# A change to a kernel

A Trainium2 kernel in raw Bass for eight cores. Each change is traced through the code before it is run; then its result is given, and at the end why.

## The inputs

From the reference program:

~~~python
kernel_name = 'mk_recurrent_d1_jaxref_1024_2a0748'
def setup_inputs(seed: int = 0):
    np.random.seed(seed)
    _w = jnp.asarray
    def _L0_attn_setup():
        import math
        import jax, jax.numpy as jnp
        import numpy as np
        NUM_HEADS = 8
        ATTN_STD = np.array([1.0, 2.0, 4.0, 8.0, 1.0, 2.0, 4.0, 8.0], dtype=np.float32)
        ATTN_OFFSET = np.array([-1.0, -2.0, -4.0, -8.0, -1.0, -2.0, -4.0, -8.0], dtype=np.float32)
        def _gaussian_attn_weights(qlen, dtype):
            stds = jnp.asarray(ATTN_STD, dtype=dtype)[:, None, None]
            offs = jnp.asarray(ATTN_OFFSET, dtype=dtype)[:, None, None]
            q = jnp.arange(qlen, dtype=dtype)[None, :, None]
            k = jnp.arange(qlen, dtype=dtype)[None, None, :]
            dist = k - q - offs
            inv_norm = 1.0 / (stds * math.sqrt(2.0 * math.pi))
            return inv_norm * jnp.exp(-0.5 * (dist / stds) ** 2)
        key = jax.random.key(seed)
        k1, k2, k3 = jax.random.split(key, 3)
        B, L, D = (2, 2048, 1024)
        values = jax.random.normal(k1, (B, L, D), dtype=jnp.float32)
        input_weights = 0.02 * jax.random.normal(k2, (D, D), dtype=jnp.float32)
        output_weight = 0.02 * jax.random.normal(k3, (D, D), dtype=jnp.float32)
        return {'values': values, 'input_weights': input_weights, 'output_weight': output_weight}
    _L0_attn_in = _L0_attn_setup()
    def _L0_ffn_setup():
        import jax, jax.numpy as jnp
        import numpy as np
        NUM_EXPERTS = 8
        HIDDEN = 1024
        FFN = 4096
        BATCH = 2
        SEQ = 2048
        key = jax.random.key(seed)
        k_x, k_g, k_u, k_d = jax.random.split(key, 4)
        scale_in = 1.0 / np.sqrt(HIDDEN)
        scale_mid = 1.0 / np.sqrt(FFN)
        return {'hidden_states': jax.random.normal(k_x, (BATCH, SEQ, HIDDEN), dtype=jnp.float32), 'Wg': jax.random.normal(k_g, (NUM_EXPERTS, HIDDEN, FFN), dtype=jnp.float32) * scale_in, 'Wu': jax.random.normal(k_u, (NUM_EXPERTS, HIDDEN, FFN), dtype=jnp.float32) * scale_in, 'Wd': jax.random.normal(k_d, (NUM_EXPERTS, FFN, HIDDEN), dtype=jnp.float32) * scale_mid}
    _L0_ffn_in = _L0_ffn_setup()
    _d = {
        "L0_attn_values": _L0_attn_in["values"],
        "L0_attn_input_weights": _L0_attn_in["input_weights"],
        "L0_attn_output_weight": _L0_attn_in["output_weight"],
        "L0_ffn_Wg": _L0_ffn_in["Wg"],
        "L0_ffn_Wu": _L0_ffn_in["Wu"],
        "L0_ffn_Wd": _L0_ffn_in["Wd"],
    }
    _x0 = _d["L0_attn_values"]
    _d["L0_attn_values"] = jax.random.normal(jax.random.fold_in(jax.random.key(seed), 1), (2, 8192, 1024), dtype=_x0.dtype)
    del _x0
    return _d
~~~

## The kernel

This version passes the check below.

~~~python
import numpy as np
from contextlib import ExitStack
import concourse.bass as bass
import concourse.mybir as mybir
from concourse.bass_utils import run_bass_kernel_spmd
F32 = mybir.dt.float32
F16 = mybir.dt.float16
BF16 = mybir.dt.bfloat16
I32 = mybir.dt.int32
AF = mybir.ActivationFunctionType
ALU = mybir.AluOpType
D = 1024
JC = 8
F = 4096
E = 8
R = 2048
HALO = 128
NT = (R + 2 * HALO) // 128
NM = R // 128
QB = 4
NH = 8
NS = 4
LO = [14, 28, 54, 108]
HI = [144, 160, 190, 252]
PW = [LO[s] + HI[s] for s in range(NS)]
PO = [sum(PW[:s]) for s in range(NS)]
A11, A12, A22, S1, S2, S3, S4 = range(7)
B11, B21, B22, T3, T1, T2, T4 = range(7)
PRODUCTS = [("a", A11, B11, True), ("c", S3, T3, True), ("a", S2, T2, False), ("b", A12, B21, True),
            ("a", S1, T1, False), ("c", A22, T4, False), ("a", S4, B22, False)]
C_BLOCKS = ((0, 0), (1, 1), (1, 0))
GPC = 4
NP = 2
NG = E * F // 256
NQ = NG // GPC
LAST = NP * NG + 2 * NP * NQ - 1
NGU = 4
NHS = GPC + 1
UNITS = []
for _c in range(NP * NQ):
    UNITS.append(("U", _c // NQ, _c % NQ, 0))
    if _c:
        UNITS += [("D", (_c - 1) // NQ, (_c - 1) % NQ, _j) for _j in range(2)]
    UNITS += [("U", _c // NQ, _c % NQ, _g) for _g in range(1, GPC)]
UNITS += [("D", NP - 1, NQ - 1, _j) for _j in range(2)]
AT = {_u: _k for _k, _u in enumerate(UNITS)}
N_U, N_AF, N_PL = [0], [0], [0]
for _u in UNITS:
    N_U.append(N_U[-1] + (_u[0] == "U"))
    N_AF.append(N_AF[-1] + (1 if _u[0] == "U" else 2))
    N_PL.append(N_PL[-1] + (3 if _u[0] == "U" else 6))
FINALS = []
_k = AT["D", 0, NQ - 1, 1]
for _f, (_after, _who, _send) in enumerate([(_k, "V", _k + 1), (_k, "V", _k + 1), (_k + 1, "V", _k + 2),
                                            (_k + 1, "G", _k + 1), (_k + 2, "G", _k + 2), (_k + 3, "G", _k + 3),
                                            (_k + 4, "G", _k + 4), (_k + 4, "V", _k + 4)]):
    FINALS.append((0, 2 * (_f // 4) + _f % 2 + 4 * (_f % 4 // 2), AT["D", 0, NQ - 1, _f // 4], _after, _who, _send))
_k = AT["D", NP - 1, NQ - 1, 1]
for _f, _who in enumerate(["VG", "VG", "VG", "VG", "VG", "VP", "VP", "VP"]):
    FINALS.append((1, 2 * (_f // 4) + _f % 2 + 4 * (_f % 4 // 2), AT["D", 1, NQ - 1, _f // 4], _k, _who, None))
F1 = 8
N_FV = [2 * sum("V" in t[4] for t in FINALS[:_f + 1]) for _f in range(16)]
N_FG = [2 * sum("G" in t[4] for t in FINALS[:_f + 1]) for _f in range(16)]
FB = [0, 1, 0, 1, 0, 1, 2, 3, 4, 5, 0, 1, 2, 3, 4, 5]
V_ORDER = [("T", 0), ("T", 1), ("V", 0, 0, 0), ("T", 2), ("V", 1, 0, 0), ("V", 2, 0, 0)]
V_ORDER += [("V", _i, 0, 1) for _i in range(3)] + [("V", _i, 1, 0) for _i in range(3)]
V_ORDER += [("T", 3), ("V", 3, 0, None)] + [("V", _i, 1, 1) for _i in range(3)]
V_ORDER += [("T", 4), ("V", 3, 1, None), ("T", 5)]
for _i in range(4, NT):
    V_ORDER.append(("V", _i, 0, None))
    if _i + 2 < NT:
        V_ORDER.append(("T", _i + 2))
    V_ORDER.append(("V", _i, 1, None))
V_BANK, V_FREE = {}, {}
_last = [_t[1:3] for _t in V_ORDER if _t[0] == "V" and _t[3] != 0]
for _t in V_ORDER:
    if _t[0] == "V" and _t[1:3] not in V_BANK:
        _n = len(V_BANK)
        V_FREE[_t[1:3]] = _last.index(list(V_BANK)[_n - 6]) + 1 if _n >= 6 else 0
        V_BANK[_t[1:3]] = _n % 6
class Mem:
    pass
def group(unit):
    return unit[1] * NG + unit[2] * GPC + unit[3]
def chunk(unit):
    return unit[1] * NQ + unit[2]
def finals_after(k, who):
    return [f for f, t in enumerate(FINALS) if t[3] == k and who in t[4]]
def att_cols(qb, h, kt):
    s = h % NS
    k0 = 128 * kt - 512 * qb
    a, b = max(0, k0 - LO[s]), min(512, k0 + HI[s])
    return a, b, PO[s] + a - (k0 - LO[s])
def pool_program(nc, m):
    g = nc.gpsimd
    g.dma_start(m.wiT[:, 0, :, :], m.wi_h[0]).then_inc(m.s_wi[0], 16)
    g.memset(m.ident[:, :], 0.0).then_inc(m.s_const, 1)
    g.wait_ge(m.s_const, 1)
    g.affine_select(out=m.ident[:, :], in_=m.ident[:, :], compare_op=ALU.not_equal, fill=1.0, base=0,
                    pattern=[[-1, 128]], channel_multiplier=1).then_inc(m.s_const, 1)
    g.memset(m.eps_c[:, :], 1e-5).then_inc(m.s_const, 1)
    g.iota(m.io_i[:, :], pattern=[[-1, PW[3]]], base=LO[3], channel_multiplier=1).then_inc(m.s_io, 1)
    g.wait_ge(m.s_io, 1)
    g.tensor_copy(m.io_f[:, :], m.io_i[:, :]).then_inc(m.s_io, 1)
    for iq in range(1, 4):
        g.wait_ge(m.s_x[iq - 1], 16)
        g.dma_start(m.wiT[:, iq, :, :], m.wi_h[iq]).then_inc(m.s_wi[iq], 16)
    g.wait_ge(m.s_xn, NT - 1)
    g.dma_start(m.woT[:, :, :], m.wo_h[:, :, :]).then_inc(m.s_wo, 16)
    def load_gu(n):
        g.dma_start(m.gu_raw(n), m.wgu_h[n % NG]).then_inc(m.s_gu[n % NGU], 16)
    def load_wd(n):
        for r in (T3, B11, B22, B21):
            g.dma_start(m.wd(r), m.wd_h[n % NQ, r]).then_inc(m.s_wd[r], 16)
    g.wait_ge(m.s_xn, NT)
    g.wait_ge(m.s_tp, NT)
    load_gu(0)
    load_gu(1)
    g.wait_ge(m.s_v, 2 * NT)
    load_wd(0)
    g.wait_ge(m.s_s, NM)
    load_gu(2)
    load_gu(3)
    def final_product(f):
        t = FINALS[f][1]
        g.wait_ge(m.s_fl[m.place(f)], m.landed(f))
        for dh in range(2):
            cols = slice(512 * dh, 512 * (dh + 1))
            y = m.g_sb[:, t, cols]
            g.wait_ge(m.s_fs, 2 * f + dh + 1)
            g.tensor_tensor(y, y, m.sf(f)[:, cols], op=ALU.mult).then_inc(m.s_fg, 1)
    def send(f):
        ps, t, _, _, who, _ = FINALS[f]
        r0 = 1024 * ps + 128 * t
        if f == 0:
            g.wait_ge(m.s_pre, 16 * 8)
        if who == "G":
            g.wait_ge(m.s_fg, N_FG[f])
        else:
            g.wait_ge(m.s_fv, N_FV[f])
        g.dma_start(m.out_h[r0:r0 + 128, :], m.g_sb[:, t, :], accum_op=ALU.add).then_inc(m.s_out[f % 4], 16)
    def final_sum(f):
        t = FINALS[f][1]
        g.wait_ge(m.s_fl[m.place(f)], m.landed(f))
        for dh in range(2):
            cols = slice(512 * dh, 512 * (dh + 1))
            y = m.g_sb[:, t, cols]
            g.wait_ge(m.s_fv, N_FV[f] - 1 + dh)
            g.tensor_tensor(y, y, m.xf(f)[:, cols], op=ALU.add).then_inc(m.s_fg, 1)
    for k, unit in enumerate(UNITS):
        if unit[0] == "U":
            n = group(unit)
            if n == 2:
                for b in range(4):
                    g.wait_ge(m.s_sst[b], 16 * (NM // 4))
            for i, (blk, tg, tu) in enumerate(((A11, 0, 1), (A22, 2, 3), (S3, 4, 5))):
                g.wait_ge(m.s_sl, 4 * N_U[k] + i + 1)
                g.wait_ge(m.s_c, 6 * k + 2 * i + 2)
                g.tensor_tensor(m.H(blk, n), m.tmp[:, tg, :], m.tmp[:, tu, :], op=ALU.mult).then_inc(m.s_pl, 1)
            if n + NGU < NP * NG:
                g.wait_ge(m.s_pr, 14 * (k + 1))
                load_gu(n + NGU)
        else:
            first = unit[2] == 0
            if first and unit[1]:
                for b in range(4):
                    g.wait_ge(m.s_out[b], 16 * (unit[3] + 1))
            for i, (th, dh) in enumerate(C_BLOCKS):
                for x in range(2):
                    y = m.g_sb[:, 4 * th + 2 * unit[3] + x, 512 * dh:512 * (dh + 1)]
                    if k == LAST:
                        g.wait_ge(m.s_sn, 6 * k + 2 * i + x + 1)
                    else:
                        g.wait_ge(m.s_c, 6 * k + 2 * i + x + 1)
                    if first:
                        g.tensor_copy(y, m.tmp[:, 2 * i + x, :]).then_inc(m.s_pl, 1)
                    else:
                        g.tensor_tensor(y, y, m.tmp[:, 2 * i + x, :], op=ALU.add).then_inc(m.s_pl, 1)
            if unit[3] == 1 and chunk(unit) + 1 < NP * NQ:
                g.wait_ge(m.s_pr, 14 * (k + 1))
                load_wd(chunk(unit) + 1)
        for f, t in enumerate(FINALS):
            if t[3] == k and t[4] == "G":
                final_product(f)
            elif t[3] == k and t[4] == "VG":
                final_sum(f)
            if t[5] == k:
                send(f)
def sync_program(nc, m):
    s = nc.sync
    for i in range(NT):
        if i >= 4:
            s.wait_ge(m.s_xn, i - 3)
        s.dma_start(m.x_t[:, i % 4, :], m.x_h[128 * i:128 * (i + 1), :]).then_inc(m.s_x[i % 4], 16)
    for t in range(NM):
        s.wait_ge(m.s_se, t + 1)
        s.dma_start(m.s_h[128 * t:128 * (t + 1), :], m.s_st(t)).then_inc(m.s_sst[t % 4], 16)
    for b in range(4):
        s.wait_ge(m.s_sst[b], 16 * (NM // 4))
    for t in range(8):
        s.wait_ge(m.s_pr, 14 * (20 + 4 * t))
        s.dma_start(m.out_h[128 * t:128 * (t + 1), :],
                    m.x_h[HALO + 128 * t:HALO + 128 * (t + 1), :]).then_inc(m.s_pre, 16)
    s.wait_ge(m.s_pr, 14 * (AT["U", 0, NQ - 1, GPC - 1] + 1))
    for f in range(16):
        r0 = 1024 * FINALS[f][0] + 128 * FINALS[f][1]
        if 4 <= f < F1:
            s.wait_ge(m.s_out[f - 4], 16)
        elif f == F1:
            for b in range(4):
                s.wait_ge(m.s_out[b], 32)
        elif f >= F1 + 2:
            s.wait_ge(m.s_pr, 14 * (AT["U", NP - 1, NQ - 1, min(f - F1 - 2, GPC - 1)] + 1))
        s.dma_start(m.sf(f), m.s_h[r0:r0 + 128, :]).then_inc(m.s_fl[m.place(f)], 16)
        if f >= F1:
            s.dma_start(m.xf(f), m.x_h[HALO + r0:HALO + r0 + 128, :]).then_inc(m.s_fl[m.place(f)], 16)
    def store(f, halves):
        ps, t, _, _, who, _ = FINALS[f]
        r0 = 1024 * ps + 128 * t
        for i in range(halves):
            cols = slice(D // halves * i, D // halves * (i + 1))
            if "G" in who:
                s.wait_ge(m.s_fg, N_FG[f] - (halves - 1 - i))
            else:
                s.wait_ge(m.s_fv, N_FV[f] - (halves - 1 - i))
            s.dma_start(m.out_h[r0:r0 + 128, cols], m.g_sb[:, t, cols]).then_inc(m.s_out[4], 16)
    for f, halves in ((8, 1), (9, 1), (10, 1), (11, 1), (13, 1), (12, 2), (14, 2), (15, 2)):
        store(f, halves)
    for b in range(4):
        s.wait_ge(m.s_out[b], 32)
    s.wait_ge(m.s_out[4], 16 * 11)
def act_program(nc, m):
    a = nc.scalar
    def table(s):
        std = float(2 ** s)
        inv_norm = 1.0 / (std * np.sqrt(2.0 * np.pi))
        o = LO[3] - LO[s]
        if s == 0:
            a.wait_ge(m.s_io, 2)
        else:
            a.wait_ge(m.s_pt, 3 * s)
        a.activation(m.ptmp[:, 0:PW[s]], m.io_f[:, o:o + PW[s]], AF.Square,
                     bias=1.0, scale=1.0 / std).then_inc(m.s_pt, 1)
        a.wait_ge(m.s_pt, 3 * s + 1)
        a.activation(m.ptmp[:, 0:PW[s]], m.ptmp[:, 0:PW[s]], AF.Exp, scale=-0.5).then_inc(m.s_pt, 1)
        a.wait_ge(m.s_pt, 3 * s + 2)
        a.mul(m.ptab[:, PO[s]:PO[s] + PW[s]], m.ptmp[:, 0:PW[s]], inv_norm).then_inc(m.s_pt, 1)
    def sqrt(i):
        a.wait_ge(m.s_ag, i + 1)
        a.activation(m.st(i)[:, 2:3], m.st(i)[:, 1:2], AF.Sqrt,
                     bias=m.eps_c[:, 0:1], scale=1.0).then_inc(m.s_sq, 1)
    a.wait_ge(m.s_const, 3)
    a.activation(m.ptmp[:, 0:1], m.eps_c[:, 0:1], AF.Sqrt)
    n_sq, v = 0, 0
    for item in V_ORDER:
        if item[0] == "T":
            i = item[1]
            while n_sq < min(NT, i + 2):
                sqrt(n_sq)
                n_sq += 1
            a.wait_ge(m.s_tp, i + 1)
            a.activation(m.xT_tile(i), m.bank_16(6 + i % 2).rearrange("p (a f) -> p a f", a=JC),
                         AF.Copy).then_inc(m.s_xT, 1)
            if i == NT - 1:
                table(0)
                table(1)
        elif item[3] != 0:
            _, i, ih, _ = item
            a.wait_ge(m.s_v, v + 1)
            a.activation(m.vtok(i)[:, 512 * ih:512 * (ih + 1)], m.bank(V_BANK[i, ih]), AF.Copy).then_inc(m.s_vt, 1)
            v += 1
            if (i, ih) == (NT - 2, 1):
                table(2)
    table(3)
    for b in range(0, NH * QB, 2):
        h, qb = b % NH, b // NH
        a.wait_ge(m.s_at, b + 1)
        a.activation(m.attT[:, h, 512 * qb:512 * (qb + 1)], m.bank(b % 4), AF.Copy).then_inc(m.s_ae[0], 1)
    for t in range(NM):
        a.wait_ge(m.s_s, t + 1)
        if t >= 4:
            a.wait_ge(m.s_sst[t % 4], 16 * (t // 4))
        a.activation(m.s_st(t), m.bank(4 + 2 * (t % 2), 1024), AF.Copy).then_inc(m.s_se, 1)
    def final_silu(f, dh):
        t, k = FINALS[f][1], FINALS[f][2]
        x, i = t % 2, [[0, None], [2, 1]][t // 4][dh]
        if i is None:
            a.wait_ge(m.s_af, N_AF[k] + x + 1)
        elif k == LAST:
            a.wait_ge(m.s_c, 6 * k + 2 * i + x + 1)
        else:
            a.wait_ge(m.s_pl, N_PL[k] + 2 * i + x + 1)
        y = m.g_sb[:, t, 512 * dh:512 * (dh + 1)]
        if f < F1:
            a.activation(y, y, AF.Silu).then_inc(m.s_fs, 1)
            return
        q = 2 * (f - F1) + dh
        users = [r for r in range(q) if FB[r] == FB[q]]
        if users:
            a.wait_ge(m.s_fv, N_FV[F1 - 1] + users[-1] + 1)
        elif FB[q] >= 2:
            a.wait_ge(m.s_c, 6 * LAST + (2 if FB[q] < 4 else 6))
        a.activation(m.fb(q), y, AF.Silu).then_inc(m.s_fs, 1)
    for k, unit in enumerate(UNITS):
        if k == LAST:
            a.wait_ge(m.s_af, N_AF[k])
            final_silu(F1, 0)
            final_silu(F1, 1)
        for i, bank in enumerate((m.a, m.c, m.a)):
            for x in range(2):
                if k:
                    step = i + 1 if UNITS[k - 1][0] == "U" else 2 * i + x + 1
                    a.wait_ge(m.s_pl, N_PL[k - 1] + step)
                    if 2 * i + x == 2 and UNITS[k - 1][0] == "U":
                        a.wait_ge(m.s_af, N_AF[k])
                a.wait_ge(m.s_pr, 14 * k + 2 * i + x + 1)
                a.activation(m.tmp[:, 2 * i + x, :], bank(k, x), AF.Copy).then_inc(m.s_sn, 1)
            if k == LAST and i < 2:
                final_silu(F1 + 1, i)
        if unit[0] == "U":
            for i in range(3):
                a.wait_ge(m.s_c, 6 * k + 2 * i + 1)
                a.activation(m.tmp[:, 2 * i, :], m.tmp[:, 2 * i, :], AF.Silu).then_inc(m.s_sl, 1)
            a.wait_ge(m.s_pr, 14 * k + 13)
            a.wait_ge(m.s_pl, N_PL[k] + 2)
            a.activation(m.tmp[:, 2, :], m.a(k, 0), AF.Silu).then_inc(m.s_sl, 1)
        for f, t in enumerate(FINALS):
            if t[3] == k and f not in (F1, F1 + 1):
                final_silu(f, 0)
                final_silu(f, 1)
def dve_program(nc, m):
    v = nc.vector
    def stats(i):
        v.wait_ge(m.s_x[i % 4], 16 * (i // 4 + 1))
        v.bn_stats(m.st(i)[:, 4:10], m.x_t[:, i % 4, 0:512]).then_inc(m.s_bn, 1)
        v.bn_stats(m.st(i)[:, 10:16], m.x_t[:, i % 4, 512:1024]).then_inc(m.s_bn, 1)
        v.wait_ge(m.s_bn, 2 * i + 2)
        v.bn_aggr(m.st(i)[:, 0:2], m.st(i)[:, 4:16]).then_inc(m.s_ag, 1)
    for i in range(NT):
        if i < 7:
            stats(i)
        if 6 <= i < NT - 1:
            stats(i + 1)
        v.wait_ge(m.s_sq, i + 1)
        v.reciprocal(m.st(i)[:, 3:4], m.st(i)[:, 2:3]).then_inc(m.s_rc, 1)
        v.wait_ge(m.s_rc, i + 1)
        if i >= 2:
            v.wait_ge(m.s_tp, i - 1)
        v.tensor_scalar(m.xn_b[:, i % 2, :], m.x_t[:, i % 4, :], m.st(i)[:, 0:1], m.st(i)[:, 3:4],
                        op0=ALU.subtract, op1=ALU.mult).then_inc(m.s_xn, 1)
    for b in range(1, NH * QB, 2):
        h, qb = b % NH, b // NH
        v.wait_ge(m.s_at, b + 1)
        v.tensor_copy(m.attT[:, h, 512 * qb:512 * (qb + 1)], m.bank(b % 4)).then_inc(m.s_ae[1], 1)
    def x_sum(r, ps):
        a21 = m.xT[:, ps, 0:4, 512:1024]
        if r == S1:
            v.tensor_tensor(m.X(S1, ps), a21, m.X(A22, ps), op=ALU.add).then_inc(m.s_xs, 1)
        elif r == S3:
            v.wait_ge(m.s_xs, 4 * ps + 1)
            v.tensor_tensor(m.X(S3, ps), m.X(A11, ps), a21, op=ALU.subtract).then_inc(m.s_xs, 1)
        elif r == S2:
            v.wait_ge(m.s_xs, 4 * ps + 1)
            v.tensor_tensor(m.X(S2, ps), m.X(S1, ps), m.X(A11, ps), op=ALU.subtract).then_inc(m.s_xs, 1)
        else:
            v.wait_ge(m.s_xs, 4 * ps + 3)
            v.tensor_tensor(m.X(S4, ps), m.X(A12, ps), m.X(S2, ps), op=ALU.subtract).then_inc(m.s_xs, 1)
    def gu_sums(n):
        w = lambda r: m.gu_sb[:, n % NGU, 1024 * r:1024 * (r + 1)]
        v.wait_ge(m.s_gu[n % NGU], 16 * (n // NGU + 1))
        v.tensor_tensor(w(T1), w(T3), w(B11), op=ALU.subtract).then_inc(m.s_cg, 1)
        v.wait_ge(m.s_cg, 4 * n + 1)
        v.tensor_tensor(w(T3), w(B22), w(T3), op=ALU.subtract).then_inc(m.s_cg, 1)
        v.tensor_tensor(w(T2), w(B22), w(T1), op=ALU.subtract).then_inc(m.s_cg, 1)
        v.wait_ge(m.s_cg, 4 * n + 3)
        v.tensor_tensor(w(T4), w(B21), w(T2), op=ALU.subtract).then_inc(m.s_cg, 1)
    def wd_sums(n, half):
        if half == 0:
            for r in (T3, B11, B22, B21):
                v.wait_ge(m.s_wd[r], 16 * (n + 1))
            v.tensor_tensor(m.wd(T1), m.wd(T3), m.wd(B11), op=ALU.subtract).then_inc(m.s_cw, 1)
            v.wait_ge(m.s_cw, 4 * n + 1)
            v.tensor_tensor(m.wd(T3), m.wd(B22), m.wd(T3), op=ALU.subtract).then_inc(m.s_cw, 1)
        else:
            v.tensor_tensor(m.wd(T2), m.wd(B22), m.wd(T1), op=ALU.subtract).then_inc(m.s_cw, 1)
            v.wait_ge(m.s_cw, 4 * n + 3)
            v.tensor_tensor(m.wd(T4), m.wd(B21), m.wd(T2), op=ALU.subtract).then_inc(m.s_cw, 1)
    v.wait_ge(m.s_at, NH * QB)
    for r in (S1, S3, S2, S4):
        x_sum(r, 0)
    gu_sums(0)
    gu_sums(1)
    def final_sums(f):
        t, who = FINALS[f][1], FINALS[f][4]
        v.wait_ge(m.s_fl[m.place(f)], m.landed(f))
        col = [slice(0, 512), slice(512, 1024)]
        y = [m.g_sb[:, t, c] for c in col]
        g = y if f < F1 else [m.fb(2 * (f - F1) + dh) for dh in range(2)]
        for dh in range(2):
            v.wait_ge(m.s_fs, 2 * f + dh + 1)
            if who == "VP":
                v.tensor_tensor(g[dh], g[dh], m.sf(f)[:, col[dh]], op=ALU.mult).then_inc(m.s_fx, 1)
            else:
                v.tensor_tensor(y[dh], g[dh], m.sf(f)[:, col[dh]], op=ALU.mult).then_inc(m.s_fv, 1)
        if who == "VP":
            n = 2 * sum(u[4] == "VP" for u in FINALS[:f])
            for dh in range(2):
                v.wait_ge(m.s_fx, n + dh + 1)
                v.tensor_tensor(y[dh], g[dh], m.xf(f)[:, col[dh]], op=ALU.add).then_inc(m.s_fv, 1)
    for k, unit in enumerate(UNITS):
        if k == LAST:
            final_sums(F1)
            final_sums(F1 + 1)
        if unit == ("U", NP - 1, NQ - 1, GPC - 1):
            wd_sums(chunk(unit), 1)
        turn = unit == ("U", 0, NQ - 1, GPC - 1)
        for i, bank in enumerate((m.b, m.a, m.c)):
            for x in range(2):
                if k < LAST:
                    t = m.tmp[:, 2 * i + x, :]
                    v.wait_ge(m.s_sn, 6 * k + 2 * i + x + 1)
                else:
                    th, dh = C_BLOCKS[i]
                    t = m.g_sb[:, 4 * th + 2 * unit[3] + x, 512 * dh:512 * (dh + 1)]
                    v.wait_ge(m.s_pl, N_PL[k] + 2 * i + x + 1)
                v.wait_ge(m.s_pr, 14 * k + 7 + 2 * i + x)
                v.tensor_tensor(t, t, bank(k, x), op=ALU.add).then_inc(m.s_c, 1)
            if turn:
                v.wait_ge(m.s_pr, 14 * k + 10)
                x_sum((S1, S3, S2)[i], 1)
        if turn:
            v.wait_ge(m.s_pr, 14 * (k + 1))
            x_sum(S4, 1)
        if unit[0] == "U":
            n = group(unit)
            if n == 2:
                for b in range(4):
                    v.wait_ge(m.s_sst[b], 16 * (NM // 4))
            nu = N_U[k]
            v.wait_ge(m.s_sl, 4 * nu + 4)
            v.wait_ge(m.s_pr, 14 * k + 14)
            v.tensor_tensor(m.H(A12, n), m.tmp[:, 2, :], m.a(k, 1), op=ALU.mult).then_inc(m.s_af, 1)
            v.wait_ge(m.s_pl, N_PL[k] + 3)
            v.tensor_tensor(m.H(S1, n), m.H(S3, n), m.H(A22, n), op=ALU.add).then_inc(m.s_hc, 1)
            v.wait_ge(m.s_hc, 4 * nu + 1)
            v.tensor_tensor(m.H(S3, n), m.H(A11, n), m.H(S3, n), op=ALU.subtract).then_inc(m.s_hc, 1)
            v.tensor_tensor(m.H(S2, n), m.H(S1, n), m.H(A11, n), op=ALU.subtract).then_inc(m.s_hc, 1)
            v.wait_ge(m.s_hc, 4 * nu + 3)
            v.wait_ge(m.s_af, N_AF[k + 1])
            v.tensor_tensor(m.H(S4, n), m.H(A12, n), m.H(S2, n), op=ALU.subtract).then_inc(m.s_hc, 1)
            if n + 2 < NP * NG:
                gu_sums(n + 2)
            if unit[3] == 2 or unit[3] == 3 and chunk(unit) + 1 < NP * NQ:
                wd_sums(chunk(unit), unit[3] - 2)
        else:
            if unit[2] == 0 and unit[1]:
                for b in range(4):
                    v.wait_ge(m.s_out[b], 16 * (unit[3] + 1))
            for x in range(2):
                y = m.g_sb[:, 2 * unit[3] + x, 512:1024]
                v.wait_ge(m.s_pr, 14 * k + 13 + x)
                if unit[2] == 0:
                    v.tensor_copy(y, m.a(k, x)).then_inc(m.s_af, 1)
                else:
                    v.tensor_tensor(y, y, m.a(k, x), op=ALU.add).then_inc(m.s_af, 1)
        for f in finals_after(k, "V"):
            if f not in (F1, F1 + 1):
                final_sums(f)
def pe_program(nc, m):
    p = nc.tensor
    for item in V_ORDER:
        if item[0] == "T":
            i = item[1]
            if i == 0:
                p.wait_ge(m.s_const, 2)
            p.wait_ge(m.s_xn, i + 1)
            if i >= 2:
                p.wait_ge(m.s_xT, i - 1)
            tb = m.bank_16(6 + i % 2)
            for jc in range(JC):
                inst = p.transpose(tb[:, 128 * jc:128 * (jc + 1)],
                                   m.xn_b[:, i % 2, 128 * jc:128 * (jc + 1)], m.ident[:, :])
            inst.then_inc(m.s_tp, 1)
        else:
            _, i, ih, part = item
            p.wait_ge(m.s_xT, i + 1)
            for iq in (2 * ih, 2 * ih + 1):
                if part in (None, iq - 2 * ih):
                    p.wait_ge(m.s_wi[iq], 16)
            if V_FREE[i, ih] and part != 1:
                p.wait_ge(m.s_vt, V_FREE[i, ih])
            out = m.bank(V_BANK[i, ih]).rearrange("p (q f) -> p q f", q=2)
            for jc in range(JC):
                if part is None:
                    inst = p.matmul(out, m.xT_tile(i)[:, jc, :], m.wiT[:, 2 * ih:2 * ih + 2, jc, :],
                                    start=(jc == 0), stop=(jc == JC - 1))
                else:
                    inst = p.matmul(out[:, part, :], m.xT_tile(i)[:, jc, :], m.wiT[:, 2 * ih + part, jc, :],
                                    start=(jc == 0), stop=(jc == JC - 1), skip_group_check=True)
            if part != 0:
                inst.then_inc(m.s_v, 1)
    p.wait_ge(m.s_vt, 2 * NT)
    for b in range(NH * QB):
        h, qb = b % NH, b // NH
        if b >= 4:
            p.wait_ge(m.s_ae[b % 2], (b - 4) // 2 + 1)
        if b < NS:
            p.wait_ge(m.s_pt, 3 * (b + 1))
        kts = range(4 * qb - 1, 4 * qb + 5)
        for kt in kts:
            c0, c1, o = att_cols(qb, h, kt)
            inst = p.matmul(m.bank(b % 4)[:, c0:c1], m.vtok(kt + 1)[:, 128 * h:128 * (h + 1)],
                            m.ptab[:, o:o + c1 - c0], start=(kt == kts[0]), stop=(kt == kts[-1]),
                            skip_group_check=True)
        inst.then_inc(m.s_at, 1)
    p.wait_ge(m.s_wo, 16)
    for t in range(NM):
        if t % 4 == 0:
            p.wait_ge(m.s_ae[0], 4 * (t // 4 + 1))
            p.wait_ge(m.s_ae[1], 4 * (t // 4 + 1))
        if t >= 2:
            p.wait_ge(m.s_se, t - 1)
        for ih in range(2):
            for jc in range(JC):
                inst = p.matmul(m.bank(4 + 2 * (t % 2) + ih), m.attT[:, jc, 128 * t:128 * (t + 1)],
                                m.woT[:, jc, 512 * ih:512 * (ih + 1)],
                                start=(jc == 0), stop=(jc == JC - 1))
        inst.then_inc(m.s_s, 1)
    for k, unit in enumerate(UNITS):
        if unit[0] == "U":
            p.wait_ge(m.s_cg, 4 * (group(unit) + 1))
        else:
            p.wait_ge(m.s_cw, 4 * (chunk(unit) + 1))
            u = AT["U", unit[1], unit[2], GPC - 1]
        for i, (where, ra, rb, start) in enumerate(PRODUCTS):
            for x in range(2):
                if unit[0] == "U" and ra >= S1:
                    p.wait_ge(m.s_xs, 4 * unit[1] + {S1: 1, S3: 2, S2: 3, S4: 4}[ra])
                elif unit[0] == "D" and ra >= S1:
                    p.wait_ge(m.s_hc, 4 * N_U[u] + {S1: 1, S3: 2, S2: 3, S4: 4}[ra])
                elif unit[0] == "D" and ra == A12:
                    p.wait_ge(m.s_af, N_AF[u + 1])
                elif unit[0] == "D":
                    p.wait_ge(m.s_pl, N_PL[u] + {A11: 1, A22: 2}[ra])
                if i == 0 and k >= 2:
                    if UNITS[k - 2][0] == "D":
                        p.wait_ge(m.s_af, N_AF[k - 2] + x + 1)
                    elif x == 0:
                        p.wait_ge(m.s_sl, 4 * N_U[k - 2] + 4)
                    else:
                        p.wait_ge(m.s_af, N_AF[k - 1])
                elif i == 1 and k == 0:
                    p.wait_ge(m.s_se, NM)
                elif i == 1:
                    p.wait_ge(m.s_c, 6 * (k - 1) + 5 + x)
                elif i == 2:
                    p.wait_ge(m.s_sn, 6 * k + 1 + x)
                elif i == 3 and k:
                    p.wait_ge(m.s_c, 6 * (k - 1) + 1 + x)
                elif i == 4:
                    p.wait_ge(m.s_sn, 6 * k + 5 + x)
                elif i == 5:
                    p.wait_ge(m.s_sn, 6 * k + 3 + x)
                elif i == 6:
                    p.wait_ge(m.s_c, 6 * k + 3 + x)
                out = (m.a if where == "a" else m.b if where == "b" else m.c)(k, x)
                for kt in range(4):
                    if unit[0] == "U":
                        n = group(unit)
                        lhs = m.gu(n, rb, x, kt)
                        rhs = m.X(ra, unit[1])[:, kt, :]
                    else:
                        j = 2 * unit[3] + x
                        lhs = m.H(ra, GPC * chunk(unit) + kt)[:, 128 * j:128 * (j + 1)]
                        rhs = m.wd(rb)[:, 512 * kt:512 * (kt + 1)]
                    inst = p.matmul(out, lhs, rhs, start=(start and kt == 0), stop=(kt == 3),
                                    skip_group_check=True)
                inst.then_inc(m.s_pr, 1)
def build_program():
    nc = bass.Bass("TRN2", target_bir_lowering=False)
    m = Mem()
    m.x_h = nc.dram_tensor("x", [NT * 128, D], F32, kind="ExternalInput")
    m.wi_h = nc.dram_tensor("wiT", [4, 128, JC, 256], F32, kind="ExternalInput")
    m.wo_h = nc.dram_tensor("woT", [128, JC, D], F32, kind="ExternalInput")
    m.wgu_h = nc.dram_tensor("wgu", [NG, 128, 4 * 1024], F32, kind="ExternalInput")
    m.wd_h = nc.dram_tensor("wd", [NQ, 4, 128, 2048], F32, kind="ExternalInput")
    m.out_h = nc.dram_tensor("out", [R, D], F32, kind="ExternalOutput")
    m.s_h = nc.dram_tensor("s_spill", [R, D], F32, kind="Internal")
    with ExitStack() as es:
        def sbuf(name, shape, dt):
            return es.enter_context(nc.sbuf_tensor(name, shape, dt))
        def sem(name):
            return es.enter_context(nc.semaphore(name))
        m.xT = sbuf("xnT", [128, NP, JC, 1024], F16)
        xs = sbuf("x_sums", [128, 3, 4, 512], F16)
        x_at = {S1: 0, S2: 1, S4: 2}
        def x_op(r, ps):
            if r in x_at:
                return xs[:, x_at[r], :, :]
            k0 = 4 if r in (A12, A22) else 0
            c0 = 0 if r in (A11, A12) else 512
            return m.xT[:, ps, k0:k0 + 4, c0:c0 + 512]
        m.X = x_op
        m.g_sb = sbuf("g_sb", [128, 8, D], F32)
        h_sb = sbuf("h_sb", [128, NHS, 7, 512], BF16)
        m.H = lambda r, n: h_sb[:, n % NHS, r, :]
        wd_sb = sbuf("wd_sb", [128, 7, 2048], BF16)
        m.wd = lambda r: wd_sb[:, r, :]
        m.gu_sb = sbuf("gu_sb", [128, NGU, 7 * 1024], BF16)
        m.gu_raw = lambda n: m.gu_sb[:, n % NGU, 0:4096]
        m.gu = lambda n, r, x, kt: m.gu_sb[:, n % NGU, 1024 * r + 512 * x + 128 * kt:
                                           1024 * r + 512 * x + 128 * kt + 128]
        m.tmp = sbuf("tmp", [128, 6, 512], F32)
        stat = sbuf("stat", [128, 4, 16], F32)
        m.st = lambda i: stat[:, i % 4, :]
        m.ident = sbuf("ident", [128, 128], F16)
        m.eps_c = sbuf("eps_c", [128, 1], F32)
        m.attT = m.g_sb[:, :, :].rearrange("p a b -> p (a b)").bitcast(BF16).rearrange("p (a f) -> p a f", a=JC)
        h_flat = h_sb[:, :, :, :].rearrange("p a b c -> p (a b c)")
        wd_flat = wd_sb[:, :, :].rearrange("p a b -> p (a b)")
        m.wiT = wd_flat[:, 0:8192].rearrange("p (q a f) -> p q a f", q=4, a=JC)
        m.vtok = lambda i: h_flat[:, D * i:D * (i + 1)] if i < 15 else wd_flat[:, 8192 + D * (i - 15):8192 + D * (i - 14)]
        s_st = h_flat[:, 7168:15360].bitcast(F32)
        m.s_st = lambda t: s_st[:, D * (t % 4):D * (t % 4) + D]
        gu_flat = m.gu_sb[:, :, :].rearrange("p a b -> p (a b)")
        m.x_t = gu_flat[:, 0:8192].bitcast(F32).rearrange("p (a f) -> p a f", a=4)
        m.xn_b = gu_flat[:, 8192:10240].bitcast(F16).rearrange("p (a f) -> p a f", a=2)
        m.woT = gu_flat[:, 14336:22528].rearrange("p (a f) -> p a f", a=JC)
        xs_flat = xs[:, :, :, :].rearrange("p a b c -> p (a b c)")
        xTh = xs_flat[:, 0:2048].rearrange("p (a b c) -> p a b c", a=2, b=JC)
        m.ptab = xs_flat[:, 2048:2048 + sum(PW)].bitcast(BF16)
        pt_w = xs_flat[:, 3072:3072 + 6 * PW[3]].bitcast(F32)
        m.io_f, m.ptmp = pt_w[:, 0:PW[3]], pt_w[:, PW[3]:2 * PW[3]]
        m.io_i = pt_w[:, 2 * PW[3]:3 * PW[3]].bitcast(I32)
        m.xT_tile = lambda i: (m.xT[:, (i - 1) // 8, :, 128 * ((i - 1) % 8):128 * ((i - 1) % 8) + 128]
                               if 0 < i < NT - 1 else xTh[:, 0 if i == 0 else 1, :, :])
        fin = m.xT[:, :, :, :].rearrange("p s a b -> p (s a b)").bitcast(F32)
        def final_at(f, xs01):
            if f < F1:
                return fin[:, D * (f % 4):D * (f % 4) + D]
            if f in (8, 9, 14, 15):
                o = 2048 * {8: 0, 9: 1, 14: 2, 15: 3}[f] + D * xs01
                return fin[:, o:o + D]
            slot = (NP * NG + f - F1 - 2 - GPC) % NGU
            return m.gu_sb[:, slot, 2048 * xs01:2048 * xs01 + 2048].bitcast(F32)
        m.place = lambda f: f % 4 if f < F1 else f - 4
        m.landed = lambda f: 16 * (f // 4 + 1) if f < F1 else 32
        m.sf = lambda f: final_at(f, 0)
        m.xf = lambda f: final_at(f, 1)
        psum = es.enter_context(nc.psum_tensor("psum", [128, 4096], F32))
        psum_16 = psum[:, :].bitcast(F16)
        m.bank = lambda i, w=512: psum[:, 512 * i:512 * i + w]
        m.bank_16 = lambda i: psum_16[:, 1024 * i:1024 * (i + 1)]
        m.a = lambda k, x: m.bank(2 * (k % 2) + x)
        m.b = lambda k, x: m.bank(4 + x)
        m.c = lambda k, x: m.bank(6 + x)
        m.fb = lambda q: m.bank(FB[q] + 2 if FB[q] >= 2 else 2 * ((LAST + 1) % 2) + FB[q])
        m.s_const, m.s_io, m.s_pt = sem("s_const"), sem("s_io"), sem("s_pt")
        m.s_x = [sem(f"s_x{i}") for i in range(4)]
        m.s_bn, m.s_ag, m.s_sq, m.s_rc = sem("s_bn"), sem("s_ag"), sem("s_sq"), sem("s_rc")
        m.s_xn, m.s_tp, m.s_xT = sem("s_xn"), sem("s_tp"), sem("s_xT")
        m.s_wi, m.s_wo = [sem(f"s_wi{i}") for i in range(4)], sem("s_wo")
        m.s_v, m.s_vt = sem("s_v"), sem("s_vt")
        m.s_at, m.s_ae = sem("s_at"), [sem("s_ae0"), sem("s_ae1")]
        m.s_s, m.s_se = sem("s_s"), sem("s_se")
        m.s_sst = [sem(f"s_sst{i}") for i in range(4)]
        m.s_gu = [sem(f"s_gu{i}") for i in range(NGU)]
        m.s_wd = [sem(f"s_wd{i}") for i in range(4)]
        m.s_xs, m.s_cg, m.s_cw = sem("s_xs"), sem("s_cg"), sem("s_cw")
        m.s_pr = sem("s_pr")
        m.s_sn, m.s_c = sem("s_sn"), sem("s_c")
        m.s_sl, m.s_pl = sem("s_sl"), sem("s_pl")
        m.s_af, m.s_hc = sem("s_af"), sem("s_hc")
        m.s_fs, m.s_fx, m.s_fv, m.s_fg, m.s_pre = sem("s_fs"), sem("s_fx"), sem("s_fv"), sem("s_fg"), sem("s_pre")
        m.s_fl = [sem(f"s_fl{i}") for i in range(12)]
        m.s_out = [sem(f"s_out{i}") for i in range(5)]
        pool_program(nc, m)
        sync_program(nc, m)
        act_program(nc, m)
        dve_program(nc, m)
        pe_program(nc, m)
    nc.finalize()
    return nc
def kernel(L0_attn_values, L0_attn_input_weights, L0_attn_output_weight,
           L0_ffn_Wg, L0_ffn_Wu, L0_ffn_Wd):
    x = np.asarray(L0_attn_values, dtype=np.float32)
    wi = np.asarray(L0_attn_input_weights, dtype=np.float32)
    wo = np.asarray(L0_attn_output_weight, dtype=np.float32)
    wg = np.asarray(L0_ffn_Wg, dtype=np.float32)
    wu = np.asarray(L0_ffn_Wu, dtype=np.float32)
    wd = np.asarray(L0_ffn_Wd, dtype=np.float32)
    B, L, _ = x.shape
    wiT = np.ascontiguousarray(wi.T.reshape(JC, 128, 4, 256).transpose(2, 1, 0, 3))
    woT = np.ascontiguousarray(wo.T.reshape(JC, 128, D).transpose(1, 0, 2))
    wgu = np.empty((E, 16, 128, 4, 2, 4, 128), dtype=np.float32)
    for x01, w in enumerate((wg, wu)):
        w7 = w.reshape(E, 2, 4, 128, 16, 2, 128)
        for r, (rh, ch) in enumerate(((0, 0), (1, 0), (1, 1), (0, 1))):
            wgu[:, :, :, r, x01] = w7[:, rh, :, :, :, ch, :].transpose(0, 3, 2, 1, 4)
    wdp = np.empty((E, 4, 4, 128, 4, 512), dtype=np.float32)
    w7 = wd.reshape(E, 4, 4, 2, 128, 2, 512)
    for r, (rh, ch) in enumerate(((0, 0), (1, 0), (1, 1), (0, 1))):
        wdp[:, :, r] = w7[:, :, :, rh, :, ch, :].transpose(0, 1, 3, 2, 4)
    nc = build_program()
    in_maps = []
    for c in range(8):
        b, s0 = c // 4, (c % 4) * R
        xp = np.zeros((NT * 128, D), dtype=np.float32)
        lo, hi = max(0, s0 - HALO), min(L, s0 + R + HALO)
        xp[lo - (s0 - HALO):hi - (s0 - HALO)] = x[b, lo:hi]
        in_maps.append({"x": xp, "wiT": wiT, "woT": woT, "wgu": wgu.reshape(NG, 128, 4096),
                        "wd": wdp.reshape(NQ, 4, 128, 2048)})
    res = run_bass_kernel_spmd(nc, in_maps, core_ids=list(range(8)))
    out = np.empty((B, L, D), dtype=np.float32)
    for c in range(8):
        b, s0 = c // 4, (c % 4) * R
        out[b, s0:s0 + R] = res.results[c]["out"]
    return out
~~~

## The check

Each version is built for the chip and then run in the instruction-level simulator with its race detector on. The run must end, and the outputs must be finite and agree with the reference within bounds. A version can fail by a data race, a semaphore race, a deadlock, NaN or inf, wrong values, a read of memory that it has not written, or a refusal by the build. The simulator fills memory that was never written with NaN and refuses most reads of bytes that still belong to an earlier tile.

## Change 1, to the kernel above

~~~diff
--- before.py
+++ after.py
@@ -51,16 +51,25 @@
     N_PL.append(N_PL[-1] + (3 if _u[0] == "U" else 6))
 FINALS = []
 _k = AT["D", 0, NQ - 1, 1]
-for _f, (_after, _who, _send) in enumerate([(_k, "V", _k + 1), (_k, "V", _k + 1), (_k + 1, "V", _k + 2),
-                                            (_k + 1, "G", _k + 1), (_k + 2, "G", _k + 2), (_k + 3, "G", _k + 3),
-                                            (_k + 4, "G", _k + 4), (_k + 4, "V", _k + 4)]):
-    FINALS.append((0, 2 * (_f // 4) + _f % 2 + 4 * (_f % 4 // 2), AT["D", 0, NQ - 1, _f // 4], _after, _who, _send))
+for _f, (_after, _who, _send, _silu) in enumerate([
+        (_k, "V", _k + 1, _k), (_k + 1, "V", _k + 2, _k), (_k + 2, "V", _k + 3, _k), (_k + 1, "G", _k + 1, _k),
+        (_k + 2, "G", _k + 2, _k + 1), (_k + 3, "G", _k + 3, _k + 2), (_k + 3, "V", _k + 4, _k + 2),
+        (_k + 4, "V", _k + 4, _k + 3)]):
+    FINALS.append((0, 2 * (_f // 4) + _f % 2 + 4 * (_f % 4 // 2), AT["D", 0, NQ - 1, _f // 4], _after, _who, _send,
+                   _silu))
 _k = AT["D", NP - 1, NQ - 1, 1]
 for _f, _who in enumerate(["VG", "VG", "VG", "VG", "VG", "VP", "VP", "VP"]):
-    FINALS.append((1, 2 * (_f // 4) + _f % 2 + 4 * (_f % 4 // 2), AT["D", 1, NQ - 1, _f // 4], _k, _who, None))
+    FINALS.append((1, 2 * (_f // 4) + _f % 2 + 4 * (_f % 4 // 2), AT["D", 1, NQ - 1, _f // 4], _k, _who, None, _k))
 F1 = 8
 N_FV = [2 * sum("V" in t[4] for t in FINALS[:_f + 1]) for _f in range(16)]
 N_FG = [2 * sum("G" in t[4] for t in FINALS[:_f + 1]) for _f in range(16)]
+T_AFTER = {AT["U", 0, 0, _g]: _g + 2 for _g in range(3)}
+for _c in range(1, NP * NQ):
+    _ps, _q = _c // NQ, _c % NQ
+    for _n, _u in enumerate((("U", _ps, _q, 0), ("D", (_c - 1) // NQ, (_c - 1) % NQ, 0),
+                             ("D", (_c - 1) // NQ, (_c - 1) % NQ, 1), ("U", _ps, _q, 1))):
+        if GPC * _c + 1 + _n < NP * NG:
+            T_AFTER[AT[_u]] = GPC * _c + 1 + _n
 FB = [0, 1, 0, 1, 0, 1, 2, 3, 4, 5, 0, 1, 2, 3, 4, 5]
 V_ORDER = [("T", 0), ("T", 1), ("V", 0, 0, 0), ("T", 2), ("V", 1, 0, 0), ("V", 2, 0, 0)]
 V_ORDER += [("V", _i, 0, 1) for _i in range(3)] + [("V", _i, 1, 0) for _i in range(3)]
@@ -130,7 +139,7 @@
             g.wait_ge(m.s_fs, 2 * f + dh + 1)
             g.tensor_tensor(y, y, m.sf(f)[:, cols], op=ALU.mult).then_inc(m.s_fg, 1)
     def send(f):
-        ps, t, _, _, who, _ = FINALS[f]
+        ps, t, _, _, who, _, _ = FINALS[f]
         r0 = 1024 * ps + 128 * t
         if f == 0:
             g.wait_ge(m.s_pre, 16 * 8)
@@ -157,6 +166,9 @@
                 g.wait_ge(m.s_sl, 4 * N_U[k] + i + 1)
                 g.wait_ge(m.s_c, 6 * k + 2 * i + 2)
                 g.tensor_tensor(m.H(blk, n), m.tmp[:, tg, :], m.tmp[:, tu, :], op=ALU.mult).then_inc(m.s_pl, 1)
+            for f in finals_after(k, "G"):
+                if f < F1:
+                    final_product(f)
             if n + NGU < NP * NG:
                 g.wait_ge(m.s_pr, 14 * (k + 1))
                 load_gu(n + NGU)
@@ -180,9 +192,7 @@
                 g.wait_ge(m.s_pr, 14 * (k + 1))
                 load_wd(chunk(unit) + 1)
         for f, t in enumerate(FINALS):
-            if t[3] == k and t[4] == "G":
-                final_product(f)
-            elif t[3] == k and t[4] == "VG":
+            if t[3] == k and t[4] == "VG":
                 final_sum(f)
             if t[5] == k:
                 send(f)
@@ -205,7 +215,10 @@
     for f in range(16):
         r0 = 1024 * FINALS[f][0] + 128 * FINALS[f][1]
         if 4 <= f < F1:
-            s.wait_ge(m.s_out[f - 4], 16)
+            if FINALS[f - 4][4] == "G":
+                s.wait_ge(m.s_fg, N_FG[f - 4])
+            else:
+                s.wait_ge(m.s_fv, N_FV[f - 4])
         elif f == F1:
             for b in range(4):
                 s.wait_ge(m.s_out[b], 32)
@@ -215,7 +228,7 @@
         if f >= F1:
             s.dma_start(m.xf(f), m.x_h[HALO + r0:HALO + r0 + 128, :]).then_inc(m.s_fl[m.place(f)], 16)
     def store(f, halves):
-        ps, t, _, _, who, _ = FINALS[f]
+        ps, t, _, _, who, _, _ = FINALS[f]
         r0 = 1024 * ps + 128 * t
         for i in range(halves):
             cols = slice(D // halves * i, D // halves * (i + 1))
@@ -325,7 +338,7 @@
             a.wait_ge(m.s_pl, N_PL[k] + 2)
             a.activation(m.tmp[:, 2, :], m.a(k, 0), AF.Silu).then_inc(m.s_sl, 1)
         for f, t in enumerate(FINALS):
-            if t[3] == k and f not in (F1, F1 + 1):
+            if t[6] == k and f not in (F1, F1 + 1):
                 final_silu(f, 0)
                 final_silu(f, 1)
 def dve_program(nc, m):
@@ -353,17 +366,16 @@
         v.wait_ge(m.s_at, b + 1)
         v.tensor_copy(m.attT[:, h, 512 * qb:512 * (qb + 1)], m.bank(b % 4)).then_inc(m.s_ae[1], 1)
     def x_sum(r, ps):
-        a21 = m.xT[:, ps, 0:4, 512:1024]
-        if r == S1:
-            v.tensor_tensor(m.X(S1, ps), a21, m.X(A22, ps), op=ALU.add).then_inc(m.s_xs, 1)
-        elif r == S3:
-            v.wait_ge(m.s_xs, 4 * ps + 1)
-            v.tensor_tensor(m.X(S3, ps), m.X(A11, ps), a21, op=ALU.subtract).then_inc(m.s_xs, 1)
+        if r == S3:
+            v.tensor_tensor(m.X(S3, ps), m.X(A11, ps), m.X(S3, ps), op=ALU.subtract).then_inc(m.s_xs, 1)
         elif r == S2:
             v.wait_ge(m.s_xs, 4 * ps + 1)
-            v.tensor_tensor(m.X(S2, ps), m.X(S1, ps), m.X(A11, ps), op=ALU.subtract).then_inc(m.s_xs, 1)
-        else:
-            v.wait_ge(m.s_xs, 4 * ps + 3)
+            v.tensor_tensor(m.X(S2, ps), m.X(A22, ps), m.X(S3, ps), op=ALU.subtract).then_inc(m.s_xs, 1)
+        elif r == S1:
+            v.wait_ge(m.s_xs, 4 * ps + 2)
+            v.tensor_tensor(m.X(S1, ps), m.X(A11, ps), m.X(S2, ps), op=ALU.add).then_inc(m.s_xs, 1)
+        else:
+            v.wait_ge(m.s_xs, 4 * ps + 2)
             v.tensor_tensor(m.X(S4, ps), m.X(A12, ps), m.X(S2, ps), op=ALU.subtract).then_inc(m.s_xs, 1)
     def gu_sums(n):
         w = lambda r: m.gu_sb[:, n % NGU, 1024 * r:1024 * (r + 1)]
@@ -386,10 +398,11 @@
             v.wait_ge(m.s_cw, 4 * n + 3)
             v.tensor_tensor(m.wd(T4), m.wd(B21), m.wd(T2), op=ALU.subtract).then_inc(m.s_cw, 1)
     v.wait_ge(m.s_at, NH * QB)
-    for r in (S1, S3, S2, S4):
+    for r in (S3, S2, S1, S4):
         x_sum(r, 0)
     gu_sums(0)
     gu_sums(1)
+    x_sum(S3, 1)
     def final_sums(f):
         t, who = FINALS[f][1], FINALS[f][4]
         v.wait_ge(m.s_fl[m.place(f)], m.landed(f))
@@ -425,12 +438,9 @@
                     v.wait_ge(m.s_pl, N_PL[k] + 2 * i + x + 1)
                 v.wait_ge(m.s_pr, 14 * k + 7 + 2 * i + x)
                 v.tensor_tensor(t, t, bank(k, x), op=ALU.add).then_inc(m.s_c, 1)
-            if turn:
-                v.wait_ge(m.s_pr, 14 * k + 10)
-                x_sum((S1, S3, S2)[i], 1)
-        if turn:
-            v.wait_ge(m.s_pr, 14 * (k + 1))
-            x_sum(S4, 1)
+            if turn and i == 0:
+                v.wait_ge(m.s_pr, 14 * k + 6)
+                x_sum(S2, 1)
         if unit[0] == "U":
             n = group(unit)
             if n == 2:
@@ -448,8 +458,11 @@
             v.wait_ge(m.s_hc, 4 * nu + 3)
             v.wait_ge(m.s_af, N_AF[k + 1])
             v.tensor_tensor(m.H(S4, n), m.H(A12, n), m.H(S2, n), op=ALU.subtract).then_inc(m.s_hc, 1)
-            if n + 2 < NP * NG:
-                gu_sums(n + 2)
+            if turn:
+                x_sum(S1, 1)
+                x_sum(S4, 1)
+            if k in T_AFTER:
+                gu_sums(T_AFTER[k])
             if unit[3] == 2 or unit[3] == 3 and chunk(unit) + 1 < NP * NQ:
                 wd_sums(chunk(unit), unit[3] - 2)
         else:
@@ -463,6 +476,8 @@
                     v.tensor_copy(y, m.a(k, x)).then_inc(m.s_af, 1)
                 else:
                     v.tensor_tensor(y, y, m.a(k, x), op=ALU.add).then_inc(m.s_af, 1)
+            if k in T_AFTER:
+                gu_sums(T_AFTER[k])
         for f in finals_after(k, "V"):
             if f not in (F1, F1 + 1):
                 final_sums(f)
@@ -535,7 +550,7 @@
         for i, (where, ra, rb, start) in enumerate(PRODUCTS):
             for x in range(2):
                 if unit[0] == "U" and ra >= S1:
-                    p.wait_ge(m.s_xs, 4 * unit[1] + {S1: 1, S3: 2, S2: 3, S4: 4}[ra])
+                    p.wait_ge(m.s_xs, 4 * unit[1] + {S3: 1, S2: 2, S1: 3, S4: 4}[ra])
                 elif unit[0] == "D" and ra >= S1:
                     p.wait_ge(m.s_hc, 4 * N_U[u] + {S1: 1, S3: 2, S2: 3, S4: 4}[ra])
                 elif unit[0] == "D" and ra == A12:
~~~

### Trace

1. The diff, hunk by hunk.
 - `FINALS` gains a seventh field (the unit after which ACT does the silu). Pass-0 owners become V,V,V,G,G,G,V,V.
 - `T_AFTER` is new: unit index to the group whose weight sums DVE forms.
 - `send` and `store` unpack seven fields.
 - Pool: `final_product` moves before `load_gu` in the U branch.
 - Sync: for `4 <= f < F1`, the wait on `s_out[f - 4]` becomes `s_fg` or `s_fv`.
 - ACT: final silus are keyed by `t[6]`.
 - DVE: `x_sum` is rewritten (S3 in place, order S3,S2,S1,S4). `x_sum(S3, 1)` runs early; S2, S1 and S4 of pass 1 run at the turn. `gu_sums` follows `T_AFTER`.
 - PE: the `s_xs` map becomes S3:1, S2:2, S1:3, S4:4.

2. Tuples. Pass 0 appends `(0, t, AT, _after, _who, _send, _silu)` and pass 1 `(1, t, AT, _k, _who, None, _k)`. Both have seven fields, matching `ps, t, _, _, who, _, _`. The indices 1, 2, 4, 5 and 6 point where they are used.

3. Does the new `x_sum` read the right bytes? `x_at` lacks S3, so `x_op` gives k0 = 0, c0 = 512: `xT[:, ps, 0:4, 512:1024]`, the old `a21`. S3 = A11 - A21 in place; S2 = A22 - S3 = A21 + A22 - A11; S1 = A11 + S2 = A21 + A22; S4 = A12 - S2. The algebra is the old one, and no product names A21. The waits 4ps+1 and 4ps+2 cover the reads of S3 and S2. The early `x_sum(S3, 1)` comes after `v.wait_ge(m.s_at, NH * QB)`, by which point PE's earlier V matmuls on `xT` have completed.

4. Turn, unit ("U", 0, 63, 3), index k. `s_xs` stands at 5 (four for pass 0, then S3 of pass 1). S2 overwrites `xs[1]`, whose last pass-0 reader is product 2, ending at 14k+6; that value is waited for. S1 and S4 come after DVE waited `14 * k + 14`, beyond products 4 and 6. They raise `s_xs` to 7 and 8, as the PE map expects. Unit k+1 on PE needs 5, 6, 7, 8; DVE's part of unit k needs no PE work of k+1. No cycle arises.

5. Does `T_AFTER` cover every group in time? 0 and 1 are formed up front; 2, 3, 4 after U(0,0,0..2). For c = 1: 5 after U0, 6 after D0, 7 after D1, 8 after U1. Middle c = 32: 129, 130, 131, 132. Last c = 63: 253, 254, 255; 256 is cut off. The order rises, so `s_cg` of 4n+1 and 4n+3 still names one group. U(c,1) needs 4c+1, formed two units earlier. For group 4c+4, Pool loads after U(c,0) and DVE sums after U(c,1). Slot reuse waits for `s_pr`, behind PE's own `s_cg` wait. The late final loads into gu slots 0..3 wait for the PE units that last used them. This closes.

6. Pass-0 finals; let K = AT["D",0,63,1]. K+1, K+2, K+3 are U(1,0,1..3) and K+4 is U(1,1,0). ACT does silus 0-3 at K, 4 at K+1, 5 and 6 at K+2, 7 at K+3, so `s_fs` rises in f order. DVE takes f0 at K, f1 at K+1, f2 at K+2, f6 at K+3, f7 at K+4; `N_FV` is 2,4,6,8,10. Pool takes f3,f4,f5 at K+1..K+3, all U units, so the moved loop reaches each; `N_FG` is 2,4,6. Sync loads f4 after `s_fv` 2, f5 after 4, f6 after 6, f7 after `s_fg` 2, each before its consumer needs it. The spill slot `fin[f%4]` is free then, because the wait names both multiplications that read it. No deadlock is visible.

7. What went with the old sync wait? `send(f)` increments `s_out[f % 4]`, so f0 and f4 share `s_out[0]`. Previously the load of `sf(4)` waited for `s_out[0] >= 16`, f4's product waited for that load, and `send(4)` waited for the product. The 16 of f0 therefore landed before f4's DMA could start. Now the load waits only for `s_fv`, meaning that the multiplication of f0 is finished and saying nothing of its store.

8. Does something else order the two stores? Pool issues `send(0)` at K+1 after `s_pre` and `s_fv` 2; at K+2 it runs `final_product(4)` (waits `s_fl[0]` 32, `s_fs` 9 and 10) and `send(4)` (waits `s_fg` 4). The chain to those values is the sync load, ACT's silu and Pool's multiply; none waits for `s_out[0]`. `load_gu` waits for `s_pr`, not for stores. Being on one queue is not enough: the Trainium skill's page on DMA: Bandwidth & Descriptors says that the engines finish independently and that two DMAs through the same engine are not ordered. The same holds for f1 and f5 (sent K+2, K+3), f2 and f6 (K+3, K+4), and f3 and f7 (K+1, K+4).

9. Is there a wait that cares? At ("D",1,0,0), unit K+5, both Pool and DVE run `wait_ge(m.s_out[b], 16 * (unit[3] + 1))`, that is 16 for j = 0. All eight sends have been issued by Pool before it. `s_out[0]` can take 16 from f0 and 16 from f4, mixed; 16 may be met as, say, 10 of f0 and 6 of f4. The same page warns of exactly this arithmetic for two DMAs in flight on one semaphore. The wait is meant to say that f0's store has read `g_sb[:, 0, :]`, which unit K+5 then overwrites with `tensor_copy`.

10. Could the overlap be harmless in time? Store f0 would normally finish within a unit, so the values would likely be right. A detector working by recorded order still finds increments of f4 unordered with those of f0 against a wait for 16. The waits for 32, at `f == F1` on sync and at j = 1, count every increment and are sound. The unproved overwrite of `g_sb` follows from the same gap, as a second reading of it.

11. Weighing. Sums, weight slots, silu order and tuples close. The fault is the lost order between paired stores on `s_out[0..3]`, present on every schedule as missing order. It should be reported as a wait that different increments can meet; a data race on `g_sb` is the next possibility, and a pass remains only if the detector takes stores of one Pool queue as ordered. The forecast is a semaphore race.

Verdict before the run: it fails with a semaphore race (chance of passing: 16 in 100).

### Result

The version failed with a semaphore race.

~~~text
SemaphoreRace: Pool (I-2500) waits for semaphore $165 s_out0 >= 16, which can be met by Pool (I-2442) (incremented it to 16) and also by Pool (I-2464) (incremented it to 32): on hardware the wait may pass after either.
~~~

## Trying a fix

Steps 7 and 9 found this fault. The Pool wait for `s_out0 >= 16` is the one before ("D", 1, 0, 0). I-2442, which reaches 16, is likely `send(0)`, and I-2464, which reaches 32, `send(4)`. The same wait in `send` mends all four pairs.

~~~diff
--- before.py
+++ after.py
@@ -144,4 +144,6 @@
         if f == 0:
             g.wait_ge(m.s_pre, 16 * 8)
+        if f >= 4:
+            g.wait_ge(m.s_out[f - 4], 16)
         if who == "G":
             g.wait_ge(m.s_fg, N_FG[f])
~~~

Each of sends 4 to 7 now starts after its partner's full 16 has landed, so the second increments are ordered after those counted by the Pool and DVE waits. Pool issues 0, 3, 1, 4, 2, 5, 6, 7, so each awaited send comes earlier and no cycle arises. The early spill loads keep their product waits. The totals stay at 32. The remaining risk is a second fault hidden in the reordered sums. Chance of passing: 89 in 100.

The patched version passed the check.

The pass confirms that holding back sends 4 to 7 closes the race; the patched version was not run on a chip. The patch cures it and keeps the sums, `T_AFTER` and sync's earlier loads. It gives up overlap within each pair of stores, and Pool's later work waits too. One semaphore per store, with the waits on it adapted, would keep that overlap. The run tests all four pairs together.

## Why change 1 failed

A wait for a count may name one DMA only if later increments of that semaphore are ordered after the wait or after the increments it counts. The message and the DMA page's account of 16 single counts support this. Before the change, `s.wait_ge(m.s_out[f - 4], 16)` gave that order through the load of `sf(f)`. On a chip the wait could pass before store 0 has read `g_sb[:, 0, :]`, which `tensor_copy` then overwrites; how often was not measured.

The trace in hindsight. The forecast of the trace was right. Steps 7 to 9 decided it.

Three details are false, and the verdict rests on none of them. `NQ` is 128 // 4 = 32, so the turn in step 4 is ("U", 0, 31, 3) and K in step 6 is AT["D", 0, 31, 1]; 63 is the last chunk counted over both passes. In step 5, for c of 1 or more, group 4c+1 is formed after U(c,0), which is three units before U(c,1), not two. The rest of step 6 stands: for f4 to f6 `s_fv` 2, 4, 6 and for f7 `s_fg` 2 do cover both halves.

The result settles step 11's doubt: the checker does not take two stores of one Pool queue as ordered, and what it reports is the semaphore, not a race on `g_sb`. The patched version keeps the new sums, `T_AFTER` and sync's new waits, so the closures in steps 3 to 6, with those details corrected, hold in the simulator.

To carry over. When a wait on a DMA's completion semaphore is replaced by one on a compute count, check whether it also kept two DMAs on that semaphore from being in flight together while some other wait still asks for the first one's count.
